# A change to a kernel

A Trainium2 kernel in raw Bass. Each change is traced through the code before it is run; then its result is given, and at the end why.

## The inputs

From the reference program:

~~~python
kernel_name = 'mk_prb_d1_jaxref_r8_603534'
_drawn_inputs = setup_inputs
def setup_inputs(seed: int=0):
    np.random.seed(seed)
    _w = jnp.asarray
    def _L0_attn_setup():
        import jax, jax.numpy as jnp
        import numpy as np
        N_HEAD = 16
        MIN_CTX = 32
        FULL_CTX = 128
        def _pruning_ratio(T):
            if T < MIN_CTX:
                return 1.0
            if T >= FULL_CTX:
                return 0.2
            progress = (T - MIN_CTX) / (FULL_CTX - MIN_CTX)
            return 0.5 - 0.3 * progress
        key = jax.random.key(seed)
        ks = jax.random.split(key, 3)
        B, T, C = (2, 256, 128)
        x = jax.random.normal(ks[0], (B, T, C), jnp.float32)
        w_attn = jax.random.normal(ks[1], (3 * C, C), jnp.float32) * 0.02
        b_attn = jnp.zeros((3 * C,), jnp.float32)
        w_proj = jax.random.normal(ks[2], (C, C), jnp.float32) * 0.02
        b_proj = jnp.zeros((C,), jnp.float32)
        return {'x': x, 'w_attn': w_attn, 'b_attn': b_attn, 'w_proj': w_proj, 'b_proj': b_proj}
    _L0_attn_in = _L0_attn_setup()
    def _L0_ffn_setup():
        import jax, jax.numpy as jnp
        import numpy as np
        B, S, D_MODEL, D_FF, E, R, TOP_K = (4, 256, 128, 512, 8, 16, 2)
        key = jax.random.key(seed)
        ks = jax.random.split(key, 9)
        sd = 1.0 / np.sqrt(D_MODEL)
        return {'hidden_states': jax.random.normal(ks[0], (B, S, D_MODEL), jnp.float32), 'wi': jax.random.normal(ks[1], (D_FF, D_MODEL), jnp.float32) * sd, 'bi': jax.random.normal(ks[2], (D_FF,), jnp.float32) * 0.01, 'wo': jax.random.normal(ks[3], (D_MODEL, D_FF), jnp.float32) * (1.0 / np.sqrt(D_FF)), 'bo': jax.random.normal(ks[4], (D_MODEL,), jnp.float32) * 0.01, 'lora_A': jax.random.normal(ks[5], (E, R, D_MODEL), jnp.float32) * sd, 'lora_B': jax.random.normal(ks[6], (E, D_FF, R), jnp.float32) * 0.02, 'gate_w': jax.random.normal(ks[7], (E, D_MODEL), jnp.float32) * sd, 'gate_b': jax.random.normal(ks[8], (E,), jnp.float32) * 0.01}
    _L0_ffn_in = _L0_ffn_setup()
    _d = {'L0_attn_x': _L0_attn_in['x'], 'L0_attn_w_attn': _L0_attn_in['w_attn'], 'L0_attn_b_attn': _L0_attn_in['b_attn'], 'L0_attn_w_proj': _L0_attn_in['w_proj'], 'L0_attn_b_proj': _L0_attn_in['b_proj'], 'L0_ffn_wi': _L0_ffn_in['wi'], 'L0_ffn_bi': _L0_ffn_in['bi'], 'L0_ffn_wo': _L0_ffn_in['wo'], 'L0_ffn_bo': _L0_ffn_in['bo'], 'L0_ffn_lora_A': _L0_ffn_in['lora_A'], 'L0_ffn_lora_B': _L0_ffn_in['lora_B'], 'L0_ffn_gate_w': _L0_ffn_in['gate_w'], 'L0_ffn_gate_b': _L0_ffn_in['gate_b']}
    _x0 = _d['L0_attn_x']
    _d['L0_attn_x'] = jax.random.normal(jax.random.fold_in(jax.random.key(seed), 1), (8, 512, 128), dtype=_x0.dtype)
    del _x0
    return _d
def setup_inputs(seed=0):
    import zlib
    import numpy as np
    out = dict(_drawn_inputs(seed))
    spreads = {'L0_attn_b_attn': (0.0, 0.531), 'L0_attn_b_proj': (0.0, 0.1)}
    factors = {'L0_attn_w_attn': 8.0,
     'L0_attn_w_proj': 3.586,
     'L0_ffn_bi': 8.0,
     'L0_ffn_bo': 6.371,
     'L0_ffn_gate_b': 23.412}
    for name, (base, spread) in spreads.items():
        noise = np.random.default_rng([zlib.crc32(name.encode()), seed]).standard_normal(out[name].shape)
        drawn = base * np.exp(spread * noise) if base else spread * noise
        out[name] = jnp.asarray(drawn.astype(out[name].dtype))
    for name, factor in factors.items():
        out[name] = (out[name] * factor).astype(out[name].dtype)
    return out
~~~

## The kernel

This version passes the check below. Parts that the changes do not touch are left out, as marked.

~~~python
from contextlib import ExitStack
import concourse.bass as bass
from concourse import mybir
F32 = mybir.dt.float32
BF16 = mybir.dt.bfloat16
ALU = mybir.AluOpType
ACT = mybir.ActivationFunctionType
AX = mybir.AxisListType.X
P = 128
B, T, C = 8, 512, 128
STEPS = 4
NH, HD = 16, 8
NA = T // P
FF, NE, R = 512, 8, 16
NF = FF // P
KEEP = max(1, int(T * 0.2)) - 1
SCALE = 1.0 / HD ** 0.5
EPS = 1e-5
BIG = 1.0e30
MARK = -3.0e38
FAST = 2
SLACK = 8 * FAST
HALVINGS = 8
REACH = 1.25
AIM = KEEP - SLACK / 2 + 0.5
PADS = SLACK
ROUNDS = -(-KEEP // 8)
WIDE = PADS + T
VW = HD + 1
Q_PART = (0, 0, 1, 1, 0, 2)
K_PART = (0, 1, 0, 1, 2, 0)
STACK = 8 * len(Q_PART)
ROWS = 96
UNITS = [(a, h, 4 // w) for a, w in ((0, 1), (1, 2), (2, 4), (3, 4)) for h in range(0, NH, 4 // w)]
NU = len(UNITS)
LAST = [max(u for u in range(NU) if UNITS[u][0] == a) for a in range(NA)]
HEADS_TO = [sum(x[2] for x in UNITS[:u + 1]) for u in range(NU)]
OFF = [P * a * (a + 1) // 2 for a in range(NA + 1)]
FOFF = [sum(T - P * x for x in range(c)) for c in range(NA + 1)]
NS_RING, NT_RING, NM_RING = 3, 2, 2
NA_RING, NP_RING = 6, 4
LAG_T, LAG_P = 3, 6
TAIL = 12
HIDDEN_AT = (14, 17, 20, 23)
FFN_JOBS = [("z", 1, "act"), ("mask0", 3, "dve"), ("mask1", 4, "dve")] + \
    [(f"h{f}{j}", HIDDEN_AT[f] + j, "act") for f in range(NF) for j in range(2)] + \
    [("down", 27, "dve")]
ATT_JOBS = [(f"yt{a}", LAST[a] + LAG_P + 2, "act") for a in range(NA)] + \
    [("proj0", 39, "dve"), ("proj1", LAST[3] + LAG_P + 4, "dve")]
PREP_AT = {
    "moments": (0, -14), "root": (0, -13), "xt": (2, -10), "q": (3, -8), "k": (4, -6),
    "rest_q": (4, -7), "second_q": (5, -6), "third_q": (6, -5),
    "rest_k": (5, -5), "second_k": (6, -4), "third_k": (7, -3),
    "gate": (8, -2), "route": (8, -1), "choices": (9, 0), "share": (10, 1),
    "s0": (11, 5), "s1": (12, 6), "s2": (13, 7), "s3": (14, 8), "v": (15, 9),
    "scan0": (12, 6), "scan1": (13, 7), "scan2": (14, 8), "scan3": (15, 9),
    "f0": (16, 10), "f1": (17, 11), "f2": (18, 12), "f3": (19, 13),
    "search": (20, 14),
    "under_narrow": (36, 30), "under_wide": (36, 31), "reach": (37, 31),
    "marks_narrow": (38, 32), "marks_wide": (38, 33),
    "top0_narrow": (39, 33), "top0_wide": (39, 34), "replace0_narrow": (39, 35), "replace0_wide": (39, 36),
    "top1_narrow": (40, 36), "top1_wide": (40, 37), "replace1_narrow": (40, 38), "replace1_wide": (40, 39),
    "flag": (41, 40),
    "mask_0": (42, 41), "mask_1": (42, 42), "mask_2": (43, 43), "mask_3": (44, 44),
}
PREP_JOBS = [("xt", "act"), ("q", "act"), ("k", "act"), ("gate", "dve"), ("v", "dve")] + \
    [(f"s{c}", "act") for c in range(NA)] + [(f"f{a}", "dve") for a in range(NA)] + [("flag", "dve")]
def at(name, n):
    return PREP_AT[name][min(n, 1)] + NU * n
SETUP_JOBS = ["w_attn", "w_in", "w_out", "lora_b", "small", "rows"]
class Plan:
    def __init__(self, steps, preps, setup):
        jobs = [(-1, (name, 0), "act") for name in SETUP_JOBS] if setup else []
        for k in range(steps):
            jobs += [(NU * k + o, (name, k), who) for name, o, who in FFN_JOBS + ATT_JOBS]
        for n in range(preps):
            jobs += [(at(name, n), (name, n), who) for name, who in PREP_JOBS]
        jobs.sort(key=lambda x: x[0])
        self.at, self.number, self.place, self.reads, self.last = {}, {}, {}, {}, []
        counts = {"act": 0, "dve": 0}
        for i, (t, key, who) in enumerate(jobs):
            self.at.setdefault(t, []).append(key)
            self.number[key] = i
            if key[0][0] == "h" and key[0][2] == "1":
                self.place[key] = self.place[key[0][:2] + "0", key[1]]
                self.last[self.place[key]] = key
            else:
                self.place[key] = len(self.last)
                self.last.append(key)
            counts[who] += 1
            self.reads[key] = (who, counts[who])
def build(nc, x, w_attn, b_attn, w_proj, b_proj, wi, bi, wo, bo, lora_a, lora_b, gate_w, gate_b, out):
    ctx = ExitStack()
    with ctx:
        def sb(name, shape, dt=F32):
            return ctx.enter_context(nc.sbuf_tensor(name, shape, dt))
        def sem(name):
            return ctx.enter_context(nc.semaphore(name))
# ... lines 99 to 116 left out
        raw_bqk = sb("raw_bqk", [2, P])
        bqk_dh = sb("bqk_dh", [2, P])
        bias_row = sb("bias_row", [1, P + NE])
        bp_row = sb("bp_row", [1, C])
        bo_row = sb("bo_row", [1, C])
        bo2_row = sb("bo2_row", [1, C])
        wq = sb("wq", [C, P])
        wk = sb("wk", [C, P])
        wv = sb("wv", [C, P])
        wi_t = sb("wi_t", [C, FF])
        wo_t = sb("wo_t", [P, NF, C])
        b_t = sb("b_t", [NE * R, FF])
        a_t = sb("a_t", [C, NE * R])
        wp_t = sb("wp_t", [P, C])
        gate_t = sb("gate_t", [C, NE])
        bi_col = sb("bi_col", [P, NF])
        bqk_col = sb("bqk_col", [P, 2])
        bias_b = sb("bias_b", [P, P + NE])
        xs = sb("xs", [P, 2, NA, C])
        stats = sb("stats", [P, NA, 6])
        mv = sb("mv", [P, NA, 2])
        var = sb("var", [P, NA])
        rstd = sb("rstd", [P, NA])
        xn = sb("xn", [P, NA, C])
        xnt = sb("xnt", [C, 2, T])
        qk32 = sb("qk32", [P, 2, T])
        parts = sb("parts", [P, 2, 3, T], BF16)
        qs = sb("qs", [ROWS, 2, NH, T], BF16)
        ks = sb("ks", [ROWS, 2, NH, T], BF16)
        va = sb("va", [P, 2, NA, NH * VW])
        s0 = sb("s0", [P, FOFF[NA]])
        ft = sb("ft", [P, FOFF[NA]])
        nf = sb("nf", [P, OFF[NA]])
        work = sb("work", [P, NA, WIDE])
        junk = sb("junk", [P, 2, T], BF16)
        greatest = sb("greatest", [P, NA])
        halves = sb("halves", [P, HALVINGS, NA])
# ... lines 154 to 182 left out
        hsum = sb("hsum", [P, NF, T])
        down = sb("down", [P, NA, C])
        mx = sb("mx", [P, NA_RING, 4])
        pr = sb("pr", [P, NP_RING, T])
# ... lines 187 to 190 left out
        def bank(name):
            return ctx.enter_context(nc.psum_tensor(name, [P, 512], F32))
# ... lines 193 to 195 left out
        ps_m = [bank(f"ps_m{i}") for i in range(NM_RING)]
        names = ["w_in", "x_in", "const", "w_prep", "scored", "masked", "shifted", "turned", "weighed",
                 "summed", "normed", "m_full", "act_read", "dve_read", "varred", "rooted", "xn_done",
                 "limited", "ruled", "split", "stacked", "less_done", "exp_done", "hot_done", "hot_wide", "scanned", "nf_done", "halved", "counted", "rested", "parted", "again",
                 "selected", "mask_done", "h_sum", "stored", "dve_chain", "pool_chain",
                 "act_chain", "sel", "zeroed"]
        s = {n: sem(n) for n in names}
        w_in, x_in, const, w_prep = s["w_in"], s["x_in"], s["const"], s["w_prep"]
        scored, masked, shifted, turned = s["scored"], s["masked"], s["shifted"], s["turned"]
        weighed, summed, normed = s["weighed"], s["summed"], s["normed"]
        m_full, act_read, dve_read = s["m_full"], s["act_read"], s["dve_read"]
        varred, rooted, xn_done, split, stacked = s["varred"], s["rooted"], s["xn_done"], s["split"], s["stacked"]
        less_done, exp_done, hot_done, hot_wide = s["less_done"], s["exp_done"], s["hot_done"], s["hot_wide"]
        scanned, nf_done, selected, mask_done = s["scanned"], s["nf_done"], s["selected"], s["mask_done"]
        h_sum, stored = s["h_sum"], s["stored"]
        dve_chain, pool_chain, act_chain, sel = s["dve_chain"], s["pool_chain"], s["act_chain"], s["sel"]
        zeroed, halved, counted, rested, parted = s["zeroed"], s["halved"], s["counted"], s["rested"], s["parted"]
        again, limited, ruled = s["again"], s["limited"], s["ruled"]
        x_d = x.rearrange("b (a p) c -> b p a c", p=P)
        out_d = out.rearrange("b (a p) c -> b p a c", p=P)
        def run_block(i, steps, preps, setup=False):
            plan = Plan(steps, preps, setup)
            into = (lambda n: 0) if setup else (lambda n: (n + 1) % 2)
            end = NU * max(steps, preps) + TAIL
            def full(name, k):
                return plan.number[name, k] + 1
            def wait_full(eng, name, k):
                eng.wait_ge(m_full, full(name, k))
            def wait_read(eng, name, k):
                who, n = plan.reads[name, k]
                eng.wait_ge(act_read if who == "act" else dve_read, n)
            def m_bank(name, k):
                return ps_m[plan.place[name, k] % NM_RING]
            with nc.Block() as block:
                def store(sp, k, part):
                    wait_read(sp, ("proj0", "proj1")[part], k)
                    lo, hi = ((0, NA - 1), (NA - 1, NA))[part]
                    b = i * STEPS + k
                    sp.dma_start(out_d[bass.ds(b, 1), :, lo:hi, :].rearrange("o p a c -> p (o a) c"),
                                 res[:, lo:hi, :]).then_inc(stored, 16)
                @block.sync
                def _(sp):
                    if setup:
                        sp.dma_start(xs[:, 0, :, :], x_d[0]).then_inc(x_in, 16)
                        sp.dma_start(raw_attn, w_attn.rearrange("(t p) c -> p t c", p=P)).then_inc(w_in, 16)
                        sp.dma_start(raw_wi, wi.rearrange("(f p) c -> p f c", p=P)).then_inc(w_in, 16)
                        sp.dma_start(raw_wo, wo).then_inc(w_in, 16)
                        for f in range(NF):
                            sp.dma_start(raw_b[:, f], lora_b[:, P * f:P * f + P, :].rearrange("e p r -> p e r"))\
                                .then_inc(w_in, 16)
                        sp.dma_start(raw_a, lora_a.rearrange("e r c -> (e r) c")).then_inc(w_in, 16)
                        sp.dma_start(raw_wp, w_proj).then_inc(w_in, 16)
                        sp.dma_start(raw_gate[:, :], gate_w).then_inc(w_in, 16)
                        sp.dma_start(raw_bi[:, :], bi.rearrange("(f p) -> f p", p=P)).then_inc(w_in, 16)
                        sp.dma_start(raw_bqk[:, :], b_attn[0:2 * P].rearrange("(t p) -> t p", p=P)).then_inc(w_in, 16)
                        sp.dma_start(bias_row[:, 0:P], b_attn[2 * P:3 * P].rearrange("(o p) -> o p", o=1))\
                            .then_inc(w_in, 16)
                        sp.dma_start(bias_row[:, P:P + NE], gate_b.rearrange("(o p) -> o p", o=1)).then_inc(w_in, 16)
                        sp.dma_start(bp_row[:, :], b_proj.rearrange("(o p) -> o p", o=1)).then_inc(w_in, 16)
                        sp.dma_start(bo_row[:, :], bo.rearrange("(o p) -> o p", o=1)).then_inc(w_in, 16)
                    def fetch(n):
                        if n >= 1:
                            wait_read(sp, "down", n - 1)
                        b = i * STEPS + (1 + n)
                        if n == STEPS - 1:
                            b = (B - STEPS) - i * (B - STEPS)
                        sp.dma_start(xs[:, into(n), :, :],
                                     x_d[bass.ds(b, 1)].rearrange("o p a c -> p (o a) c")).then_inc(x_in, 16)
                    if not setup:
                        fetch(0)
                    for k in range(max(steps, preps)):
                        if k < preps:
                            for t in range(2):
                                if t == 0 and k >= 1:
                                    sp.wait_ge(scored, NU * k)
                                if setup:
                                    sp.wait_ge(zeroed, 2)
                                sp.wait_ge(split, 2 * k + t + 1)
                                stack, part = ((qs, Q_PART), (ks, K_PART))[t]
                                for j in range(len(part)):
                                    sp.dma_start(stack[8 * j:8 * j + 8, into(k), :, :], parts[:, t, part[j], :])\
                                        .then_inc(stacked, 16)
                        if k >= 1 and steps:
                            store(sp, k - 1, 1)
                        if not setup and k + 1 < preps:
                            fetch(k + 1)
                        if k < steps:
                            store(sp, k, 0)
                    if steps:
                        store(sp, steps - 1, 1)
                        sp.wait_ge(stored, 32 * steps)
                    sp.wait_ge(stacked, 192 * preps)
                @block.gpsimd
                def _(pool):
                    chain = [0]
                    def link(ins):
                        chain[0] += 1
                        ins.then_inc(pool_chain, 1)
                        pool.wait_ge(pool_chain, chain[0])
                    if setup:
                        link(nc.gpsimd.memset(ident[:, :], 0.0))
                        nc.gpsimd.affine_select(out=ident[:, :], in_=ident[:, :], compare_op=ALU.not_equal, fill=1.0,
                                                base=0, pattern=[[-1, P]], channel_multiplier=1).then_inc(const, 1)
                        link(nc.gpsimd.memset(minus_half[:, :], -0.5))
                        link(nc.gpsimd.memset(half_mark[:, :], -MARK / 2))
                        link(nc.gpsimd.memset(not_first[:, :], 1.0))
                        link(nc.gpsimd.affine_select(out=not_first[:, 0:1], in_=not_first[:, 0:1],
                                                     compare_op=ALU.is_gt, fill=0.0, base=0, pattern=[[0, 1]],
                                                     channel_multiplier=1))
                        link(nc.gpsimd.memset(ident16[:, :], 0.0))
                        link(nc.gpsimd.affine_select(out=ident16[:, :], in_=ident16[:, :], compare_op=ALU.not_equal,
                                                     fill=1.0, base=0, pattern=[[-1, P]], channel_multiplier=1))
                        link(nc.gpsimd.memset(causal[:, :], 0.0))
                        link(nc.gpsimd.affine_select(out=causal[:, :], in_=causal[:, :], compare_op=ALU.is_ge,
                                                     fill=-BIG, base=0, pattern=[[-1, P]], channel_multiplier=1))
                        link(nc.gpsimd.iota(query[:, :], pattern=[[P, NA]], base=1, channel_multiplier=1,
                                            allow_small_or_imprecise_dtypes=True))
                        link(nc.gpsimd.iota(pad_no[:, :, :], pattern=[[0, NA], [1, PADS]], base=0, channel_multiplier=0,
                                            allow_small_or_imprecise_dtypes=True))
                        nc.gpsimd.memset(va[:, :, :, :], 1.0).then_inc(const, 1)
                    def pool_prepares(n, t):
                        if t == at("root", n):
                            pool.wait_ge(varred, n + 1)
                            if setup:
                                pool.wait_ge(pool_chain, chain[0])
                            nc.gpsimd.tensor_tensor(rstd[:, :], var[:, :], minus_half[:, :], ALU.pow).then_inc(rooted, 1)
                            pool.wait_ge(rooted, n + 1)
                            if n >= 1:
                                wait_full(pool, "xt", n - 1)
                            for a in range(NA):
                                nc.gpsimd.tensor_scalar(xn[:, a, :], xs[:, into(n), a, :], mv[:, a, 0:1],
                                                        rstd[:, a:a + 1], ALU.subtract, ALU.mult).then_inc(xn_done, 1)
                        for j in range(2):
                            if t == at(("rest_q", "rest_k")[j], n):
                                wait_read(pool, ("q", "k")[j], n)
                                nc.gpsimd.tensor_tensor(rest[:, j, :], qk32[:, j, :], parts[:, j, 0, :], ALU.subtract)\
                                    .then_inc(rested, 1)
                            if t == at(("third_q", "third_k")[j], n):
                                pool.wait_ge(parted, 2 * n + j + 1)
                                nc.gpsimd.tensor_tensor(parts[:, j, 2, :], rest[:, j, :], parts[:, j, 1, :],
                                                        ALU.subtract).then_inc(split, 1)
                        for a in range(NA):
                            if t == at(f"s{a}", n):
                                wait_read(pool, f"s{a}", n)
                                edge = s0[:, FOFF[a]:FOFF[a] + P]
                                nc.gpsimd.affine_select(out=edge, in_=edge, compare_op=ALU.is_gt, fill=0.0, base=0,
                                                        pattern=[[1, P]], channel_multiplier=-1).then_inc(ruled, 1)
                            if t == at(f"f{a}", n):
                                wait_read(pool, f"f{a}", n)
                                edge = nf[:, OFF[a] + P * a:OFF[a + 1]]
                                nc.gpsimd.tensor_tensor(edge, edge, causal[:, :], ALU.add).then_inc(nf_done, 1)
                            if t != at(f"mask_{a}", n):
                                continue
                            pool.wait_ge(limited, NA * n + a + 1)
                            edge = work[:, a, PADS + P * a:PADS + P * a + P]
                            link(nc.gpsimd.affine_select(out=edge, in_=edge, compare_op=ALU.not_equal, fill=0.0,
                                                         base=0, pattern=[[-1, P]], channel_multiplier=1))
                            if not setup:
                                pool.wait_ge(masked, NH * NA * n)
                            nc.gpsimd.tensor_tensor(mask[:, into(n), OFF[a]:OFF[a + 1]], nf[:, OFF[a]:OFF[a + 1]],
                                                    work[:, a, PADS:PADS + P * (a + 1)], ALU.subtract)\
                                .then_inc(mask_done, 1)
                    for t in range(end):
                        k, o = divmod(t, NU)
                        if k < steps:
                            a, h0, g = UNITS[o]
                            w = P * (a + 1)
                            for j in range(g):
                                col = ar[:, t % NA_RING, w * j:w * j + w]
                                pool.wait_ge(masked, NH * NA * k + HEADS_TO[o] - g + j + 1)
                                nc.gpsimd.tensor_scalar(col, col, -1.0, mx[:, t % NA_RING, j:j + 1], ALU.mult, ALU.add)\
                                    .then_inc(shifted, 1)
                        for n in range(preps):
                            pool_prepares(n, t)
                        if k < steps:
                            for f in range(NF):
                                if o == dict((n, q) for n, q, _ in FFN_JOBS)[f"h{f}1"] + 1:
                                    wait_read(pool, f"h{f}1", k)
                                    if f == 0 and k >= 1:
                                        wait_full(pool, "down", k - 1)
                                    nc.gpsimd.tensor_tensor(hsum[:, f, :], h[:, 2 * (f % 2), :], h[:, 2 * (f % 2) + 1, :],
                                                            ALU.add).then_inc(h_sum, 1)
                @block.scalar
                def _(act):
                    chain = [0]
                    def link(ins):
                        chain[0] += 1
                        ins.then_inc(act_chain, 1)
                    def copy(dst, src, name, k, last=True, **kw):
                        ins = nc.scalar.activation(dst, src, ACT.Identity, **kw)
                        ins.then_inc(act_read if last else act_chain, 1)
                    if setup:
                        wait_full(act, "w_attn", 0)
# ... lines 389 to 440 left out
                    for t in range(end):
                        k, o = divmod(t, NU)
                        for name, n in plan.at.get(t, []):
# ... lines 444 to 462 left out
                            elif name[0] == "s":
# ... lines 464 to 469 left out
                                nc.scalar.activation(s0[:, FOFF[j]:FOFF[j] + w], m[:, 0:w], ACT.Relu,
                                                     scale=not_first[:, min(j, 1):min(j, 1) + 1]).then_inc(act_read, 1)
                            elif name == "z":
                                if n >= 1:
# ... lines 474 to 498 left out
                def _(pe):
                    def fill(name, n):
# ... lines 501 to 533 left out
                        elif name in ("q", "k"):
                            wait_read(pe, "xt", n)
                            last = nc.tensor.matmul(m[:, :], (wq if name == "q" else wk)[:, :], xnt[:, c, :],
                                                    start=True, stop=True)
# ... lines 538 to 611 left out
                    def turn(u):
                        k, o = divmod(u, NU)
                        a, h0, g = UNITS[o]
                        pe.wait_ge(shifted, NH * NA * k + HEADS_TO[o])
                        if u >= NT_RING:
                            pe.wait_ge(weighed, u - NT_RING + 1)
                        for j in range(g * (a + 1)):
                            last = nc.tensor.transpose(ps_t[u % NT_RING][:, P * j:P * j + P],
                                                       ar[:, u % NA_RING, P * j:P * j + P], ident[:, :])
                        last.then_inc(turned, 1)
                    def weigh(u):
# ... lines 623 to 633 left out
                        last.then_inc(summed, 1)
                    if setup:
                        for name in SETUP_JOBS:
                            fill(name, 0)
# ... lines 638 to 647 left out
                def _(dve):
                    chain = [0]
                    def link(ins):
                        chain[0] += 1
                        ins.then_inc(dve_chain, 1)
                        dve.wait_ge(dve_chain, chain[0])
                    if setup:
                        for stack in (qs, ks):
                            nc.vector.memset(stack[:, 0].rearrange("p h t -> p (h t)").bitcast(F32), 0.0)\
# ... lines 657 to 661 left out
                        nc.vector.tensor_copy(bqk_dh[:, :].rearrange("t (d h) -> t d h", d=HD),
                                              raw_bqk[:, :].rearrange("t (h d) -> t d h", d=HD)).then_inc(w_prep, 1)
                        nc.vector.tensor_scalar(bo2_row[:, :], bo_row[:, :], 2.0, None, ALU.mult).then_inc(w_prep, 1)
                    def constants():
                        for stack in (qs, ks):
                            nc.vector.memset(stack[:, 1].rearrange("p h t -> p (h t)").bitcast(F32), 0.0)\
                                .then_inc(zeroed, 1)
                        dve.wait_ge(const, 2)
                        link(nc.vector.reciprocal(reach[:, :], query[:, :]))
                        link(nc.vector.tensor_scalar(reach[:, :], reach[:, :], REACH * KEEP, 1.0, ALU.mult, ALU.min))
                        link(nc.vector.tensor_scalar(all_low[:, :], query[:, :], KEEP + 0.5, None, ALU.is_lt))
                        for a in range(NA):
                            w = P * (a + 1)
                            link(nc.vector.memset(few[:, a:a + 1], float(w - AIM if a < 2 else w - 2 * AIM)))
                    def moments(n):
                        c = into(n)
                        dve.wait_ge(x_in, 16 * (n + 1))
                        for a in range(NA):
                            last = nc.vector.bn_stats(stats[:, a, :], xs[:, c, a, :])
                            last.then_inc(dve_chain, 1)
                            chain[0] += 1
                        dve.wait_ge(dve_chain, chain[0])
                        for a in range(NA):
                            nc.vector.bn_aggr(mv[:, a, :], stats[:, a, :]).then_inc(dve_chain, 1)
                            chain[0] += 1
                        dve.wait_ge(dve_chain, chain[0])
                        nc.vector.tensor_scalar(var[:, :], mv[:, :, 1], EPS, None, ALU.add).then_inc(varred, 1)
                    def wide(col):
                        return col.rearrange("p (a o) -> p a o", o=1).to_broadcast([P, NA, NE])
                    def choose(j):
                        link(nc.vector.tensor_reduce(best[:, j, :], logit[:, :, :], AX, ALU.max))
                        link(nc.vector.tensor_tensor(eq[:, :, :], logit[:, :, :], wide(best[:, j, :]), ALU.is_equal))
                        link(nc.vector.tensor_tensor(tie[:, :, :], eq[:, :, :], rank[:, :, :], ALU.mult))
                        link(nc.vector.tensor_reduce(best[:, 2 + j, :], tie[:, :, :], AX, ALU.max))
                        ins = nc.vector.tensor_tensor(hot[:, j], tie[:, :, :], wide(best[:, 2 + j, :]), ALU.is_equal)
                        return ins
                    def route(n):
                        wait_full(dve, "gate", n)
                        if setup:
                            wait_read(dve, "rows", 0)
                        if n >= 1:
                            dve.wait_ge(hot_wide, 2 * n)
                        m = m_bank("gate", n)
                        nc.vector.tensor_tensor(
                            logit[:, :, :], m[:, 0:NA * NE].rearrange("p (a e) -> p a e", e=NE),
                            bias_b[:, P:P + NE].rearrange("p (o e) -> p o e", o=1).to_broadcast([P, NA, NE]), ALU.add)\
                            .then_inc(dve_read, 1)
                        dve.wait_ge(dve_read, plan.reads["gate", n][1])
                        link(choose(0))
                    def route_second(n):
                        link(nc.vector.tensor_tensor(less[:, :, 0:NE], logit[:, :, :], wide(best[:, 0, :]), ALU.subtract))
                        link(nc.vector.tensor_scalar(eq[:, :, :], hot[:, 0], -BIG, None, ALU.mult))
                        link(nc.vector.tensor_tensor(logit[:, :, :], logit[:, :, :], eq[:, :, :], ALU.add))
                        link(choose(1))
                        link(nc.vector.tensor_tensor(hot[:, 1], hot[:, 1], hot[:, 0], ALU.subtract))
                        nc.vector.tensor_tensor(less[:, :, NE:NE + 1].rearrange("p a o -> p (a o)"), best[:, 1, :],
                                                best[:, 0, :], ALU.subtract).then_inc(less_done, 1)
                    def share(n):
                        dve.wait_ge(exp_done, n + 1)
                        link(nc.vector.tensor_reduce(den[:, :], expd[:, :, 0:NE], AX, ALU.add))
                        link(nc.vector.reciprocal(den[:, :], den[:, :]))
                        c = into(n)
                        link(nc.vector.tensor_scalar(vsum[:, c, :], expd[:, :, NE:NE + 1].rearrange("p a o -> p (a o)"),
                                                     1.0, None, ALU.add))
                        link(nc.vector.tensor_tensor(vsum[:, c, :], vsum[:, c, :], den[:, :], ALU.mult))
                    def forget(n, j):
                        if j == 0 and n >= 1:
                            wait_full(dve, f"f{NA - 1}", n - 1)
                        w = T - P * j
                        link(nc.vector.memset(ft[:, FOFF[j]:FOFF[j] + 1], 0.0))
                        dve.wait_ge(ruled, NA * n + j + 1)
                        nc.vector.tensor_tensor_scan(ft[:, FOFF[j] + 1:FOFF[j] + w], ones[:, 0:w - 1],
                                                     s0[:, FOFF[j]:FOFF[j] + w - 1], 0.0, ALU.mult, ALU.add)\
                            .then_inc(scanned, 1)
                    def search_start(n):
                        dve.wait_ge(dve_read, plan.reads[f"f{NA - 1}", n][1])
                        link(nc.vector.tensor_tensor(step_to[:, :], greatest[:, :], reach[:, :], ALU.mult))
                        for r in range(HALVINGS):
                            link(nc.vector.tensor_scalar(halves[:, r, :], step_to[:, :], 0.5 ** (r + 1), None, ALU.mult))
                        nc.vector.tensor_copy(cut[:, :], halves[:, 0, :]).then_inc(halved, 1)
                    def search_count(n, r):
                        dve.wait_ge(halved, (HALVINGS + 1) * n + r + 1)
                        if r == 0:
                            dve.wait_ge(nf_done, NA * (n + 1))
                            if n >= 1:
                                dve.wait_ge(mask_done, NA * n)
                        for a in (0, 1):
                            w = P * (a + 1)
                            chain[0] += 1
                            nc.vector.tensor_scalar(work[:, a, PADS:PADS + w], nf[:, OFF[a]:OFF[a + 1]], cut[:, a:a + 1],
                                                    None, ALU.is_lt, ALU.add, accum_out=above[:, a:a + 1])\
                                .then_inc(dve_chain, 1)
                    def search_step(n, r):
                        dve.wait_ge(dve_chain, chain[0])
                        dve.wait_ge(counted, 2 * HALVINGS * n + 2 * (r + 1))
                        link(nc.vector.tensor_tensor(step_to[:, :], above[:, :], few[:, :], ALU.is_ge))
                        link(nc.vector.scalar_tensor_tensor(out=step_to[:, :], in0=step_to[:, :], scalar=-0.5,
                                                            in1=halves[:, r, :], op0=ALU.add, op1=ALU.mult))
                        nc.vector.tensor_tensor(cut[:, :], cut[:, :], step_to[:, :], ALU.add).then_inc(halved, 1)
                    def under_threshold(n, tiles):
                        if 0 in tiles:
                            dve.wait_ge(halved, (HALVINGS + 1) * (n + 1))
                            link(nc.vector.scalar_tensor_tensor(out=cut[:, :], in0=all_low[:, :], scalar=-BIG / 10,
                                                                in1=cut[:, :], op0=ALU.mult, op1=ALU.add))
                        for a in tiles:
                            chain[0] += 1
                            nc.vector.tensor_scalar(work[:, a, PADS:PADS + P * (a + 1)], nf[:, OFF[a]:OFF[a + 1]],
                                                    cut[:, a:a + 1], None, ALU.is_ge, ALU.add,
                                                    accum_out=count[:, a:a + 1]).then_inc(dve_chain, 1)
                    def in_reach():
                        dve.wait_ge(dve_chain, chain[0])
                        link(nc.vector.tensor_scalar(bad[:, 0, :], count[:, :], KEEP + 0.5, None, ALU.is_gt))
                        link(nc.vector.scalar_tensor_tensor(out=bad[:, 1, :], in0=all_low[:, :], scalar=1000.0,
                                                            in1=count[:, :], op0=ALU.mult, op1=ALU.add))
                        link(nc.vector.tensor_scalar(bad[:, 1, :], bad[:, 1, :], KEEP - SLACK - 0.5, None, ALU.is_lt))
                        nc.vector.tensor_tensor(bad[:, 0, :], bad[:, 0, :], bad[:, 1, :], ALU.add).then_inc(sel, 1)
                        link(nc.vector.tensor_scalar(count[:, :], count[:, :], SLACK - KEEP, None, ALU.add))
                        link(nc.vector.tensor_tensor(pads01[:, :, :], pad_no[:, :, :],
                                                     count[:, :].rearrange("p (a o) -> p a o", o=1)
                                                     .to_broadcast([P, NA, PADS]), ALU.is_lt))
                        link(nc.vector.tensor_scalar(work[:, :, 0:PADS], pads01[:, :, :], 3.1e38, MARK, ALU.mult, ALU.add))
                    def marks(tiles):
                        for a in tiles:
                            chain[0] += 1
                            data = work[:, a, PADS:PADS + P * (a + 1)]
                            nc.vector.scalar_tensor_tensor(out=data, in0=data, scalar=MARK, in1=nf[:, OFF[a]:OFF[a + 1]],
                                                           op0=ALU.mult, op1=ALU.add).then_inc(dve_chain, 1)
                        dve.wait_ge(dve_chain, chain[0])
                    def eight_largest(tiles):
                        dve.wait_ge(dve_chain, chain[0])
                        for a in tiles:
                            chain[0] += 1
                            nc.vector.max(top8[:, a, :], work[:, a, 0:PADS + P * (a + 1)]).then_inc(dve_chain, 1)
                    def replace_largest(tiles):
                        dve.wait_ge(dve_chain, chain[0])
                        for a in tiles:
                            chain[0] += 1
                            row = work[:, a, 0:PADS + P * (a + 1)]
                            nc.vector.match_replace(row, top8[:, a, :], row, MARK).then_inc(dve_chain, 1)
                    def rounds_from_scratch(n):
                        wait_full(dve, "flag", n)
                        nc.vector.tensor_reduce(flag[:, :], m_bank("flag", n)[0:1, 0:NA], AX, ALU.add).then_inc(dve_read, 1)
                        dve.wait_ge(dve_read, plan.reads["flag", n][1])
                        dve.wait_ge(dve_chain, chain[0])
# ... lines 806 to 826 left out
                    for t in range(end):
                        k, o = divmod(t, NU)
                        for name, n in plan.at.get(t, []):
# ... lines 830 to 832 left out
                            if name == "v":
                                wait_full(dve, name, n)
                                if setup:
                                    wait_read(dve, "rows", 0)
                                    dve.wait_ge(const, 2)
                                elif n >= 1:
                                    dve.wait_ge(summed, NU * n)
                                for a in range(NA):
                                    ins = nc.vector.tensor_tensor(
                                        va[:, into(n), a, :].rearrange("p (h d) -> p h d", d=VW)[:, :, 0:HD],
                                        m[:, P * a:P * a + P].rearrange("p (h d) -> p h d", d=HD),
                                        bias_b[:, 0:P].rearrange("p (h d) -> p h d", d=HD), ALU.add)
                                ins.then_inc(dve_read, 1)
                            elif name == "gate":
# ... lines 847 to 849 left out
                            elif name[0] == "f":
                                a = int(name[1])
                                wait_full(dve, name, n)
                                if n >= 1 and a == 0:
                                    dve.wait_ge(mask_done, NA * n)
                                nc.vector.tensor_scalar(nf[:, OFF[a]:OFF[a + 1]], m[:, 0:P * (a + 1)], -1.0, None,
                                                        ALU.mult, ALU.min, accum_out=greatest[:, a:a + 1])\
                                    .then_inc(dve_read, 1)
                            elif name[0:4] == "mask":
                                j = int(name[4])
                                wait_full(dve, name, n)
                                wait_read(dve, "z", n)
                                if n >= 1:
                                    wait_full(dve, f"h{NF - 1}1", n - 1)
                                nc.vector.tensor_tensor(zm[:, j, :], m[:, :], z[:, :], ALU.mult).then_inc(dve_read, 1)
                            elif name == "down":
                                wait_full(dve, name, n)
                                for a in range(NA):
                                    ins = nc.vector.scalar_tensor_tensor(
                                        out=down[:, a, :], in0=m[:, P * a:P * a + P], scalar=vsum[:, n % 2, a:a + 1],
                                        in1=xs[:, n % 2, a, :], op0=ALU.mult, op1=ALU.add)
                                ins.then_inc(dve_read, 1)
                            elif name[0:4] == "proj":
                                lo, hi = ((0, NA - 1), (NA - 1, NA))[int(name[4])]
                                wait_full(dve, name, n)
                                wait_read(dve, "down", n)
                                if n >= 1:
                                    dve.wait_ge(stored, 32 * n)
                                nc.vector.tensor_tensor(res[:, lo:hi, :].rearrange("p a c -> p (a c)"),
                                                        m[:, 0:P * (hi - lo)],
                                                        down[:, lo:hi, :].rearrange("p a c -> p (a c)"), ALU.add)\
                                    .then_inc(dve_read, 1)
                        if k < steps:
                            a, h0, g = UNITS[o]
                            w = P * (a + 1)
                            dve.wait_ge(scored, t + 1)
                            if t >= NA_RING:
                                dve.wait_ge(turned, t - NA_RING + 1)
                            if h0 == 0 and k >= 1:
                                dve.wait_ge(mask_done, NA * (k - 1) + a + 1)
                            for j in range(g):
                                nc.vector.tensor_tensor_reduce(
                                    out=ar[:, t % NA_RING, w * j:w * j + w], in0=ps_s[t % NS_RING][:, w * j:w * j + w],
                                    in1=mask[:, k % 2, OFF[a]:OFF[a + 1]], scale=1.0, scalar=MARK, op0=ALU.add, op1=ALU.max,
                                    accum_out=mx[:, t % NA_RING, j:j + 1]).then_inc(masked, 1)
                        for kk in range(steps):
                            for a in range(NA):
                                if t == NU * kk + LAST[a] + LAG_P:
# ... lines 898 to 903 left out
                                    nc.vector.tensor_tensor(
                                        y[:, a, :, :], o3[:, :, 0:HD],
                                        rec[:, :].rearrange("p (h o) -> p h o", o=1).to_broadcast([P, NH, HD]), ALU.mult)\
                                        .then_inc(normed, 1)
                        for n in range(preps):
                            if t == at("moments", n):
                                moments(n)
                                if setup:
                                    constants()
                            if t == at("route", n):
# ... lines 914 to 941 left out
                def _(sp):
                    for one in s.values():
                        sp.sem_clear(one)
        run_block(0, 0, 1, setup=True)
        with nc.Fori(0, B // STEPS) as i:
            run_block(i, STEPS, STEPS)
_INS = ['L0_attn_x', 'L0_attn_w_attn', 'L0_attn_b_attn', 'L0_attn_w_proj', 'L0_attn_b_proj', 'L0_ffn_wi', 'L0_ffn_bi',
        'L0_ffn_wo', 'L0_ffn_bo', 'L0_ffn_lora_A', 'L0_ffn_lora_B', 'L0_ffn_gate_w', 'L0_ffn_gate_b']
def kernel(**inputs):
# ... lines 951 to 956 left out
    for name in _INS:
        a = _np.ascontiguousarray(inputs[name])
        arrays[f"in_{name}"] = a
        args.append(nc.dram_tensor(f"in_{name}", a.shape, _mybir.dt.from_np(a.dtype), kind="ExternalInput").ap())
    out = nc.dram_tensor("out", (8, 512, 128), _mybir.dt.float32, kind="ExternalOutput").ap()
# ... lines 962 to 965 left out
~~~

## The check

Each version is built for the chip and then run in the instruction-level simulator with its race detector on. The run must end, and the outputs must be finite and agree with the reference within bounds. A version can fail by a data race, a semaphore race, a deadlock, NaN or inf, wrong values, a read of memory that it has not written, or a refusal by the build. The simulator fills memory that was never written with NaN and refuses most reads of bytes that still belong to an earlier tile. The race detector takes semaphore waits and drains, with what follows from them, as order. Queue order serves between TensorE's matmuls and transposes, except in the row-tile case below; on another engine it does not order a compute instruction's write after an earlier compute instruction's read, whatever the distance. It also counts as data races, when nothing orders them, two engines on one PSUM bank and 32-partition quadrant, reads included; two matmuls from different row tiles of one tiling mode into one bank and quadrant; and two Pool instructions in which different Q7 cores both read or both write the same 16 partitions, the cores being counted from each operand's start partition. A wait on an engine's compute instruction covers its earlier compute instructions. Most reads of SBUF or PSUM bytes last written under another tensor's name are refused, padding included.

## Change 1, to the kernel above

~~~diff
--- before.py
+++ after.py
@@ -8,6 +8,7 @@
 AX = mybir.AxisListType.X
 P = 128
 B, T, C = 8, 512, 128
+XN = 4
 STEPS = 4
 NH, HD = 16, 8
 NA = T // P
@@ -48,9 +49,9 @@
 ATT_JOBS = [(f"yt{a}", LAST[a] + LAG_P + 2, "act") for a in range(NA)] + \
     [("proj0", 39, "dve"), ("proj1", LAST[3] + LAG_P + 4, "dve")]
 PREP_AT = {
-    "moments": (0, -14), "root": (0, -13), "xt": (2, -10), "q": (3, -8), "k": (4, -6),
-    "rest_q": (4, -7), "second_q": (5, -6), "third_q": (6, -5),
-    "rest_k": (5, -5), "second_k": (6, -4), "third_k": (7, -3),
+    "moments": (0, -20), "root": (0, -19), "xt": (2, -14), "q": (3, -12), "k": (4, -10),
+    "rest_q": (4, -11), "second_q": (5, -10), "third_q": (6, -9),
+    "rest_k": (5, -9), "second_k": (6, -8), "third_k": (7, -7),
     "gate": (8, -2), "route": (8, -1), "choices": (9, 0), "share": (10, 1),
     "s0": (11, 5), "s1": (12, 6), "s2": (13, 7), "s3": (14, 8), "v": (15, 9),
     "scan0": (12, 6), "scan1": (13, 7), "scan2": (14, 8), "scan3": (15, 9),
@@ -132,7 +133,7 @@
         bi_col = sb("bi_col", [P, NF])
         bqk_col = sb("bqk_col", [P, 2])
         bias_b = sb("bias_b", [P, P + NE])
-        xs = sb("xs", [P, 2, NA, C])
+        xs = sb("xs", [P, XN, NA, C])
         stats = sb("stats", [P, NA, 6])
         mv = sb("mv", [P, NA, 2])
         var = sb("var", [P, NA])
@@ -216,6 +217,7 @@
         def run_block(i, steps, preps, setup=False):
             plan = Plan(steps, preps, setup)
             into = (lambda n: 0) if setup else (lambda n: (n + 1) % 2)
+            x_into = (lambda n: 0) if setup else (lambda n: (n + 1) % XN)
             end = NU * max(steps, preps) + TAIL
             def full(name, k):
                 return plan.number[name, k] + 1
@@ -255,14 +257,17 @@
                         sp.dma_start(bo_row[:, :], bo.rearrange("(o p) -> o p", o=1)).then_inc(w_in, 16)
                     def fetch(n):
                         if n >= 1:
-                            wait_read(sp, "down", n - 1)
+                            sp.wait_ge(x_in, 16 * n)
+                        if n >= XN - 1:
+                            wait_read(sp, "down", n - (XN - 1))
                         b = i * STEPS + (1 + n)
                         if n == STEPS - 1:
                             b = (B - STEPS) - i * (B - STEPS)
-                        sp.dma_start(xs[:, into(n), :, :],
+                        sp.dma_start(xs[:, x_into(n), :, :],
                                      x_d[bass.ds(b, 1)].rearrange("o p a c -> p (o a) c")).then_inc(x_in, 16)
                     if not setup:
-                        fetch(0)
+                        for n in range(min(preps, 2)):
+                            fetch(n)
                     for k in range(max(steps, preps)):
                         if k < preps:
                             for t in range(2):
@@ -277,8 +282,8 @@
                                         .then_inc(stacked, 16)
                         if k >= 1 and steps:
                             store(sp, k - 1, 1)
-                        if not setup and k + 1 < preps:
-                            fetch(k + 1)
+                        if not setup and k + 2 < preps:
+                            fetch(k + 2)
                         if k < steps:
                             store(sp, k, 0)
                     if steps:
@@ -323,7 +328,7 @@
                             if n >= 1:
                                 wait_full(pool, "xt", n - 1)
                             for a in range(NA):
-                                nc.gpsimd.tensor_scalar(xn[:, a, :], xs[:, into(n), a, :], mv[:, a, 0:1],
+                                nc.gpsimd.tensor_scalar(xn[:, a, :], xs[:, x_into(n), a, :], mv[:, a, 0:1],
                                                         rstd[:, a:a + 1], ALU.subtract, ALU.mult).then_inc(xn_done, 1)
                         for j in range(2):
                             if t == at(("rest_q", "rest_k")[j], n):
@@ -677,7 +682,7 @@
                         c = into(n)
                         dve.wait_ge(x_in, 16 * (n + 1))
                         for a in range(NA):
-                            last = nc.vector.bn_stats(stats[:, a, :], xs[:, c, a, :])
+                            last = nc.vector.bn_stats(stats[:, a, :], xs[:, x_into(n), a, :])
                             last.then_inc(dve_chain, 1)
                             chain[0] += 1
                         dve.wait_ge(dve_chain, chain[0])
@@ -867,7 +872,7 @@
                                 for a in range(NA):
                                     ins = nc.vector.scalar_tensor_tensor(
                                         out=down[:, a, :], in0=m[:, P * a:P * a + P], scalar=vsum[:, n % 2, a:a + 1],
-                                        in1=xs[:, n % 2, a, :], op0=ALU.mult, op1=ALU.add)
+                                        in1=xs[:, n % XN, a, :], op0=ALU.mult, op1=ALU.add)
                                 ins.then_inc(dve_read, 1)
                             elif name[0:4] == "proj":
                                 lo, hi = ((0, NA - 1), (NA - 1, NA))[int(name[4])]
~~~

### Trace

1. Hunks in the diff's order.
   - `XN = 4` is a new constant.
   - `PREP_AT`: for n >= 1, moments goes -14 to -20, root -13 to -19, and xt, q, k, rest, second and third each go 4 earlier. The n = 0 entries do not move.
   - `xs` goes from 2 to XN slots.
   - `x_into` is new: `(n + 1) % XN`, or 0 in setup.
   - `fetch` gains `sp.wait_ge(x_in, 16 * n)`, its `down` wait now names n - 3 and only from n = 3, and its destination is `x_into(n)`.
   - Two fetches are issued at the block's start, and later `fetch(k + 2)` replaces `fetch(k + 1)`.
   - Pool's normalisation and `bn_stats` read `x_into(n)`; `down` reads `xs[:, n % XN]`.

2. Constants. UNITS has 4 + 8 + 16 + 16 entries, so NU = 44 and LAST = [3, 11, 27, 43]. For n = 1 the new times are moments 24, root 25, xt 30, q 32, rest_q 33, k and second_q 34, third_q and rest_k 35, second_k 36, third_k 37. For n = 2 add 44 and for n = 3 add 88, giving moments at 68 and 112.

3. Do the slots agree between producer and consumer? Preps n = 0, 1, 2, 3 write slots 1, 2, 3, 0. Steps k = 0, 1, 2, 3 read 0, 1, 2, 3 in `down`. Slot 0 of step 0 comes from setup's `xs[:, 0]` load in the first trip and from fetch(3) of the previous trip in the second. Moments and root read the slot their own fetch wrote. Batches are unchanged: for i = 0, fetches take 1, 2, 3, 4; for i = 1 they take 5, 6, 7, 0. All reads hit written bytes of the same tensor.

4. Can a fetch overwrite live data? fetch(0), (1), (2) write slots 1, 2, 3, whose last readers are steps of the previous block. fetch(3) writes slot 0, read by `down` of step 0, and `wait_read(sp, "down", 0)` stands before it. The increment for `down` sits on the last of four VectorE instructions, and a wait on it covers the earlier ones. No earlier prep in the block reads slot 0. The removed waits on down 0 and down 1 protected slots that are no longer shared.

5. Is `x_in` now ambiguous, with two loads started up front? The Trainium skill's DMA page warns that two DMAs in flight on one semaphore can fill each other's count. Here fetch(1) waits for 16, fetch(2) for 32 and fetch(3) for 48 before issue, so only one load is ever in flight. `moments(n)` waits for 16(n + 1), reached only by its own load. At the end moments(3) has waited for 64, so every load finished before the clears. The later `down` reads follow these waits on the same engine. This closes.

6. Can SP stall in its new order? It issues fetch 0 and 1, stack 0 (split 1 and 2, times 6 to 7), fetch(2) with x_in >= 32, then store(0,0) on proj0 at 39. In trip k = 1 it waits for scored >= 44 and split >= 3 and 4 (35 and 37), then proj1 of step 0 at 53, then fetch(3), which needs down 0 from time 27. Moments(3) at 112 comes well later. Trips 2 and 3 fetch nothing. proj0 of step 1 at 83 needs stored >= 32, and both stores of step 0 precede it in SP's order. No wait points at later work.

7. Does the earlier moments(n) overwrite `mv` or `var` while Pool still uses them for n - 1? VectorE has no direct wait on `xn_done`. Before moments(1) at 24, however, VectorE ran `route(0)` at 8, which waits for the full gate(0). That lies behind xt(0) in TensorE's program order, and q's visible fill waits for xt's read. The xt copy needs the transposed `xn` of prep 0, which Pool signals by `xn_done`; the transpose's own wait is in omitted part of `fill`. For n >= 2, `route(n - 1)` runs with the gate job at 44(n - 1) - 2, before 44n - 20. The moved point stays on the right side of it. Pool's rewrite of `rstd` waits for `varred`, so it inherits the order, and `xn` has `wait_full(pool, "xt", n - 1)`.

8. Does xt(1) at 30 destroy `xnt` slot 0 while step 0's FFN reads it? The FFN jobs are z at 1, masks at 3 and 4, h at 14 to 24, and down at 27. h31 at 24 is numbered before xt at 30. TensorE completes in program order, so ScalarE's wait for the full xt covers h31. After 30 come yt2 at 35, proj0 at 39 and the attention output jobs; these names concern attention, though their `fill` lines are partly left out. gate(0) and v(0) at 8 and 15 use slot 1 and precede it anyway.

9. Are `parts`, `qk32` and `rest` free when q(n) is copied? q(2) comes at 76. The stack DMAs of prep 1 go out after time 44, and its s scores at 49 to 52 need those stacks. Hence the DMAs out of `parts` are finished before q(2) in job order. For n = 3 the same gap is 93 to 96 against 120; for n = 1 it is 11 against 32. SP still waits for `scored` before overwriting `qs` and `ks`, so an earlier split never touches a live stack. The act_prepares waits are left out, but all relative distances from q to third are unchanged.

10. What of the PSUM ring of two banks? The order near the move becomes down 27, xt 30, q 32, k 34, yt2 35, proj0 39, flag 41, gate 42. It was xt, yt2, q, k, proj0. No new job lands between h{f}0 and h{f}1, whose last is at 24. `plan.number`, `place` and `reads` are rebuilt from the sorted list, so wait counts follow. Bank reuse asks for reads two places back: yt2 needs q's read at 32, proj0 needs k's at 34, gate needs proj0's at 39. None is circular.

11. Does moments(1) at 24 disturb the threshold search begun at 20? It uses `dve_chain` with absolute counts in the same engine's order and touches only `stats`, `mv`, `var`. The old time 30 also fell in the search. Pool's root at 25 waits for VectorE's work at 24, then for h31's read at 24: backward in time only.

12. Space: `xs` grows from 4 × 128 × 4 × 2 = 4096 to 8192 bytes per partition. The printed buffers sum to about 152,000 bytes with the new xs. The omitted ones (`ar`, `mask`, `h`, `zm`, `rest` and others) are unseen, so the total cannot be formed; the growth is 4 KiB.

13. Weighing. The riskiest new access is fetch(3) into slot 0, closed by `wait_read(sp, "down", n - (XN - 1))`, with the serialized `x_in` beside it. The earlier `mv` and `xnt` writes stay ordered through job order. What remains is unseen space and unseen waits in `act_prepares` and `fill`. The forecast is a pass.

Verdict before the run: it passes the check (chance of passing: 86 in 100).

### Result

The version passed the check.

## Why change 1 passed

A near version failed with a semaphore race:

~~~text
SemaphoreRace: DVE (I-5401) waits for semaphore $101 x_in >= 16, which can be met by SP (I-757) (incremented it to 16) and also by SP (I-764) (incremented it to 32): on hardware the wait may pass after either.
~~~

From that version to this one:

~~~diff
--- before.py
+++ after.py
@@ -257,4 +257,6 @@
                         sp.dma_start(bo_row[:, :], bo.rearrange("(o p) -> o p", o=1)).then_inc(w_in, 16)
                     def fetch(n):
+                        if n >= 1:
+                            sp.wait_ge(x_in, 16 * n)
                         if n >= XN - 1:
                             wait_read(sp, "down", n - (XN - 1))
~~~

The likeliest break was the early double fetch. At the block's start SP now runs `fetch(0)` and `fetch(1)`, and both loads add 16 to `x_in`, on which `moments(0)` waits for 16. The rule comes from the message and from the Trainium skill's DMA page: SDMA engines finish independently, so two loads in flight on one semaphore can fill each other's count. `sp.wait_ge(x_in, 16 * n)` holds `fetch(1)` until 16 has arrived, `fetch(2)` until 32 and `fetch(3)` until 48, so each value has one source.

The near version lacks exactly these two lines. Its message says that the DVE wait `x_in >= 16` could be met by SP (I-757) or SP (I-764), likely the loads of `fetch(0)` and `fetch(1)`. Different slots of `xs` did not help, because the shared object was the count. The old kernel was covered by `wait_read(sp, "down", n - 1)`: on VectorE `down` of step n - 1 follows `moments(n - 1)`, which had already waited for `x_in` to reach 16n.

The other risk is slot reuse. `fetch(3)` writes slot 0, last read by `down` of step 0, and `wait_read(sp, "down", n - (XN - 1))` names that read.

On a chip. No chip run of this version is shown, and a pass in the simulator leaves that open.

The trace in hindsight. Step 5 decided it: it found the shared count and the line that keeps one load in flight. Step 4 is false in "The removed waits on down 0 and down 1": before, `fetch(1)`, `fetch(2)` and `fetch(3)` waited for down 0, 1 and 2. Now the waits on down 1 and down 2 are gone, and the wait on down 0 has moved to `fetch(3)`. The slots of steps 1 and 2 are not refilled in that block, so its conclusion stands.

Steps 7, 8 and 9 rested partly on left-out lines of `fill` and `act_prepares`; step 9 assumed that the s scores need the stacks. Step 12 could not total the space. The pass settles these for the simulator and build.

To carry over. When a change issues DMA loads earlier or drops a buffer wait between loads that share one semaphore, check separately that each count which a wait names has been reached before a load beyond that count is issued; more buffer slots protect the bytes, not the count.
